# Splitting the setup-fill semaphore by engine and making Pool wait for all of its own fills in a raw Bass cross-attention kernel

A Trainium2 kernel in raw Bass, reviewed for correctness before it was run.

## The reference

~~~python
import numpy as np
import jax
import jax.numpy as jnp
def _softmax(x, axis=-1):
    return jax.nn.softmax(x, axis=axis)
def _gelu(x):
    return jax.nn.gelu(x, approximate=True)
def _silu(x):
    return jax.nn.silu(x)
def _sigmoid(x):
    return jax.nn.sigmoid(x)
def _layernorm(x, axis=-1, eps=1e-05):
    m = jnp.mean(x, axis=axis, keepdims=True)
    v = jnp.var(x, axis=axis, keepdims=True)
    return (x - m) / jnp.sqrt(v + eps)
def _scatter_add(tgt, idx, src, axis=0):
    return tgt.at[idx].add(src)
def _segment_sum(src, seg, n):
    return jax.ops.segment_sum(src, seg, n)
kernel_name = 'mk_xattn_seq_d1_seqx_r8_c16d22'
def setup_inputs(seed: int=0):
    np.random.seed(seed)
    _w = jnp.asarray
    def _rec_inputs():
        import jax
        import jax.numpy as jnp
        _rk = jax.random.key(seed)
        x = -0.0002928 + 1 * jax.random.normal(jax.random.fold_in(_rk, 1), (128, 64, 128), jnp.float32)
        _lenS = 64 - jax.random.randint(jax.random.fold_in(_rk, 7), (128,), 0, max(1, 64 // 4) + 1, jnp.int32)
        _lenS2 = 64 - jax.random.randint(jax.random.fold_in(_rk, 8), (128,), 0, max(1, 64 // 4) + 1, jnp.int32)
        _ctx_1024P = jax.random.normal(jax.random.fold_in(_rk, 11), (128, 16, 128), jnp.float32)
        _ctx_1024c = jax.random.dirichlet(jax.random.fold_in(_rk, 511), 0.3 * jnp.ones((16,), jnp.float32), (128, 64))
        _ctx_1024t = jnp.einsum('bsk,bkd->bsd', _ctx_1024c, _ctx_1024P)
        _ctx_1024t = _ctx_1024t * jax.lax.rsqrt(jnp.mean(jnp.square(_ctx_1024t)) + 1e-12) * 0.953939
        ctx_1024 = -1.39393e-06 + 0.999914 * (_ctx_1024t + 0.3 * jax.random.normal(jax.random.fold_in(_rk, 611), (128, 64, 128), jnp.float32))
        _validS = jnp.arange(64)[None, :] < _lenS[:, None]
        _validS2 = jnp.arange(64)[None, :] < _lenS2[:, None]
        _causal = jnp.tril(jnp.ones((64, 64), dtype=bool))
        mask_BxS2_ff1 = jnp.where(jnp.ones((128, 64), dtype=bool), 1.0, 0.0).astype(jnp.float32)
        return (x, ctx_1024, mask_BxS2_ff1)
    x, ctx_1024, mask_BxS2_ff1 = _rec_inputs()
    def _L0_xattn_setup():
        import jax, jax.numpy as jnp
        import numpy as np
        B, SEG, MEM, MODEL, H, D = (8, 64, 64, 128, 16, 64)
        TOT = SEG + MEM
        W_SCALE = 0.03
        key = jax.random.key(seed)
        ks = jax.random.split(key, 10)
        return {'x': jax.random.normal(ks[0], (B, SEG, MODEL), jnp.float32), 'mem': jax.random.normal(ks[1], (B, MEM, MODEL), jnp.float32), 'att_mask': jnp.ones((B, SEG), jnp.float32), 'w_q': jax.random.normal(ks[2], (MODEL, H * D), jnp.float32) * W_SCALE, 'w_k': jax.random.normal(ks[3], (MODEL, H * D), jnp.float32) * W_SCALE, 'w_v': jax.random.normal(ks[4], (MODEL, H * D), jnp.float32) * W_SCALE, 'w_r': jax.random.normal(ks[5], (MODEL, H * D), jnp.float32) * W_SCALE, 'mlp_w': jax.random.normal(ks[6], (H * D, MODEL), jnp.float32) * W_SCALE, 'u1': jax.random.normal(ks[7], (1, H, 1, D), jnp.float32), 'u2': jax.random.normal(ks[8], (1, H, 1, D), jnp.float32), 'R': jax.random.normal(ks[9], (TOT, MODEL), jnp.float32), 'ln_gamma': jnp.ones((MODEL,), jnp.float32), 'ln_beta': jnp.zeros((MODEL,), jnp.float32)}
    _L0_xattn_all = _L0_xattn_setup()
    _L0_xattn_in = {k: v for k, v in _L0_xattn_all.items() if k in ('w_q', 'w_k', 'w_v', 'w_r', 'mlp_w', 'u1', 'u2', 'R', 'ln_gamma', 'ln_beta')}
    del _L0_xattn_all
    return {'x': x, 'ctx_1024': ctx_1024, 'mask_BxS2_ff1': mask_BxS2_ff1, 'L0_xattn_w_q': _L0_xattn_in['w_q'], 'L0_xattn_w_k': _L0_xattn_in['w_k'], 'L0_xattn_w_v': _L0_xattn_in['w_v'], 'L0_xattn_w_r': _L0_xattn_in['w_r'], 'L0_xattn_mlp_w': _L0_xattn_in['mlp_w'], 'L0_xattn_u1': _L0_xattn_in['u1'], 'L0_xattn_u2': _L0_xattn_in['u2'], 'L0_xattn_R': _L0_xattn_in['R'], 'L0_xattn_ln_gamma': _L0_xattn_in['ln_gamma'], 'L0_xattn_ln_beta': _L0_xattn_in['ln_beta']}
def reference(x, ctx_1024, mask_BxS2_ff1, L0_xattn_w_q, L0_xattn_w_k, L0_xattn_w_v, L0_xattn_w_r, L0_xattn_mlp_w, L0_xattn_u1, L0_xattn_u2, L0_xattn_R, L0_xattn_ln_gamma, L0_xattn_ln_beta):
    import jax
    import jax.numpy as jnp
    def _L0_xattn_ref(x, mem, att_mask, w_q, w_k, w_v, w_r, mlp_w, u1, u2, R, ln_gamma, ln_beta):
        import jax, jax.numpy as jnp
        import numpy as np
        B, SEG, MEM, MODEL, H, D = (8, 64, 64, 128, 16, 64)
        TOT = SEG + MEM
        W_SCALE = 0.03
        h = jnp.concatenate([mem, x], axis=1)
        b, seg_len, model = x.shape
        total = h.shape[1]
        mem_len = total - seg_len
        nh, d = (u1.shape[1], u1.shape[3])
        q = (x @ w_q).reshape(b, nh, seg_len, d)
        k = (h @ w_k).reshape(b, nh, total, d)
        v = (h @ w_v).reshape(b, nh, total, d)
        r = (R[-total:] @ w_r).reshape(1, nh, total, d)
        ac = jnp.einsum('bhid,bhjd->bhij', q + u1, k)
        bd = jnp.einsum('bhid,bhjd->bhij', q + u2, r)
        i_idx = jnp.arange(seg_len)[:, None]
        j_idx = jnp.arange(total)[None, :]
        shift_idx = (j_idx - i_idx + seg_len - 1) % total
        bd = bd[:, :, i_idx, shift_idx]
        s = ac + bd
        causal = j_idx - i_idx <= mem_len
        s = jnp.where(causal, s, 0.0) / d ** 0.5
        s = jnp.where(s == 0.0, -jnp.inf, s)
        p = jax.nn.softmax(s, axis=-1)
        p = p * att_mask[:, None, :, None]
        att = (p @ v).reshape(b, seg_len, nh * d)
        out = att @ mlp_w
        y = out + x
        mu = jnp.mean(y, axis=-1, keepdims=True)
        var = jnp.mean((y - mu) ** 2, axis=-1, keepdims=True)
        return (y - mu) / jnp.sqrt(var + 1e-05) * ln_gamma + ln_beta
    x = _L0_xattn_ref(x, ctx_1024, mask_BxS2_ff1, L0_xattn_w_q, L0_xattn_w_k, L0_xattn_w_v, L0_xattn_w_r, L0_xattn_mlp_w, L0_xattn_u1, L0_xattn_u2, L0_xattn_R, L0_xattn_ln_gamma, L0_xattn_ln_beta)
    return x
_drawn_inputs = setup_inputs
def setup_inputs(seed=0):
    import zlib
    import numpy as np
    out = dict(_drawn_inputs(seed))
    spreads = {'L0_xattn_ln_gamma': (1.0, 0.2), 'L0_xattn_ln_beta': (0.0, 0.1)}
    factors = {'L0_xattn_w_q': 8.0,
     'L0_xattn_w_k': 3.731,
     'L0_xattn_w_r': 4.312,
     'L0_xattn_u1': 3.956,
     'L0_xattn_u2': 4.707,
     'L0_xattn_R': 4.326}
    for name, (base, spread) in spreads.items():
        noise = np.random.default_rng([zlib.crc32(name.encode()), seed]).standard_normal(out[name].shape)
        drawn = base * np.exp(spread * noise) if base else spread * noise
        out[name] = jnp.asarray(drawn.astype(out[name].dtype))
    for name, factor in factors.items():
        out[name] = (out[name] * factor).astype(out[name].dtype)
    return out
~~~

## The kernel before

This version failed with a data race:

~~~text
RaceCondition: Serialization hazard (Pool instruction with Q7 core 4 writing SBUF partitions 64-79 then Pool instruction with Q7 core 0 writing SBUF partitions 64-79): the earlier instruction is Pool instruction #12 and engine Pool is only synchronized with Pool instructions through #8 when the current instruction issues; two Q7 cores both reading, or both writing, the same 16 SBUF partitions at the same time can corrupt data and hang the Pool engine (seen on trn2 hardware). Make the Pool engine wait for the earlier instruction's completion before it issues the current one.
Earlier instruction:
I-758 :  PL Memset out=[dt.float32@q_diag1_set:[[4096, 128], [1, 4096]]] mode=Const constant=0  update:S[fills_done]++1
Current instruction:
I-762 :  PL TensorCopy out=[dt.float32@r_diag_set+16512:[[256, 64], [1, 128]]] in=[dt.float32@rT_set+131072:[[2048, 64], [1, 128]]]  update:S[diag_ready]++1
~~~

~~~python
from contextlib import ExitStack
import concourse.bass as bass
from concourse import mybir
def xattn_program(nc, x, h, mask, w_q, w_k, w_v, w_r, mlp_w, u1, u2, R, gamma, beta, out):
    F32, F32R = mybir.dt.float32, mybir.dt.float32r
    ALU = mybir.AluOpType
    ACT = mybir.ActivationFunctionType
    AX = mybir.AxisListType
    B, SEG, MODEL = x.shape
    TOT = h.shape[1]
    NH, D = u1.shape
    XR, HR = SEG // NH, TOT // NH
    NB = NH * D // D
    NC = NB // 2
    PAIRS = B // 2
    HP = PAIRS // 2
    GP = 4
    GROUPS = PAIRS // GP
    BANK = 512
    HALF = 64
    SHRINK = 2.0**-40
    EXP_SCALE = -(1.0 / SHRINK) / D**0.5
    EPS = 1e-5
    WIN = TOT + SEG
    TOKENS = [("tokens", k) for k in range(3)]
    FOLD = [("fold", k) for k in range(4)]
    POSVAL = []
    for k in range(16):
        POSVAL += [("pos", (k % XR, k // XR)), ("val", (k // 2, k % 2))]
    KEYS = [[("key", (g, c)) for c in range(NC)] + [("query", (g, c)) for c in range(NC // 2)] for g in range(2)]
    NEXT = TOKENS + FOLD + POSVAL + KEYS[0]
    OUT = [("out", 0)]
    PROLOGUE = [NEXT]
    LAG_T, LAG_V = 2, 3
    SLOTS = GROUPS + LAG_V
    def spread(last):
        slots = [[] for _ in range(SLOTS)]
        for k, job in enumerate(KEYS[1]):
            slots[k // 2].append(job)
        if not last:
            slots[6] += TOKENS[:2]
            slots[7] += TOKENS[2:] + FOLD[:3]
            rest = FOLD[3:] + POSVAL + KEYS[0]
            for k, job in enumerate(rest):
                slots[8 + k * (SLOTS - 8) // len(rest)].append(job)
        slots[-1] += OUT
        return slots
    BODY, LAST = spread(False), spread(True)
    ON_ACT = ("tokens", "fold", "val", "key", "query")
    ON_DVE = ("tokens", "fold", "pos", "key", "query", "out")
    def count(slots, kinds, end=None):
        return sum(k in kinds for k, _ in sum(slots, [])[:end])
    ALL = ON_ACT + ON_DVE
    PRO_JOBS, BODY_JOBS = count(PROLOGUE, ALL), count(BODY, ALL)
    PRO_ACT, BODY_ACT = count(PROLOGUE, ON_ACT), count(BODY, ON_ACT)
    PRO_DVE, BODY_DVE = count(PROLOGUE, ON_DVE), count(BODY, ON_DVE)
    RINGS = 4
    assert BODY_JOBS % RINGS == 0
    PRO_BANK = -PRO_JOBS % RINGS
    def jobs_before(n):
        return 0 if isinstance(n, int) and n < 0 else n * BODY_JOBS + PRO_JOBS
    def act_before(n):
        return 0 if isinstance(n, int) and n < 0 else n * BODY_ACT + PRO_ACT
    def dve_before(n):
        return 0 if isinstance(n, int) and n < 0 else n * BODY_DVE + PRO_DVE
    def numbered(slots, first_bank=0):
        at, result = 0, []
        for jobs in slots:
            result.append([(at + k, (first_bank + at + k) % RINGS, *job) for k, job in enumerate(jobs)])
            at += len(jobs)
        return result
    with ExitStack() as ctx:
        def sb(name, shape, dt=F32):
            return ctx.enter_context(nc.sbuf_tensor(name, shape, dt))
        def sem(name):
            return ctx.enter_context(nc.semaphore(name))
        wq = sb("wq", [128, NC * 128])
        wqT = sb("wqT", [128, NC, MODEL])
        wk_hi, wk_lo = sb("wk_hi", [128, NC * 128], F32R), sb("wk_lo", [128, NC * 128], F32R)
        wv_hi, wv_lo = sb("wv_hi", [128, NC * 128], F32R), sb("wv_lo", [128, NC * 128], F32R)
        mlp = sb("mlp", [128, NC, MODEL])
        rT = sb("rT", [128, NH * TOT])
        r_diag = sb("r_diag", [128, 2 * TOT])
        fold_hi, fold_lo = sb("fold_hi", [128, NB * TOT + SEG], F32R), sb("fold_lo", [128, NB * TOT + SEG], F32R)
        u2r = sb("u2r", [128, WIN])
        gamma_b, beta_b = sb("gamma_b", [128, MODEL]), sb("beta_b", [128, MODEL])
        ident = sb("ident", [128, 128])
        u1s, u2T = sb("u1s", [128, NH]), sb("u2T", [128, NH])
        mask_i = sb("mask_i", [128, PAIRS])
        power, epsilon = sb("power", [128, XR]), sb("epsilon", [128, XR])
        u1_head = sb("u1_head", [128, 1])
        x_tok, h_tok = sb("x_tok", [128, XR * MODEL]), sb("h_tok", [128, HR * MODEL])
        x_res = sb("x_res", [128, XR * MODEL])
        xT = sb("xT", [128, XR * B])
        xT_hi, xT_lo = sb("xT_hi", [128, XR * B], F32R), sb("xT_lo", [128, XR * B], F32R)
        hT_hi, hT_lo = sb("hT_hi", [128, HR * B], F32R), sb("hT_lo", [128, HR * B], F32R)
        kT = [sb(f"kT{g}", [128, HP * TOT]) for g in range(2)]
        q_diag = [sb(f"q_diag{g}", [128, HP * 128]) for g in range(2)]
        pos_out = [sb(f"pos_out{k}", [128, BANK]) for k in range(4)]
        val_out = [sb(f"val_out{k}", [128, BANK]) for k in range(4)]
        pos_in = [sb(f"pos_in{k}", [128, GP * TOT]) for k in range(4)]
        val_in = [sb(f"val_in{k}", [128, 2, GP, D]) for k in range(4)]
        prob = [sb(f"prob{k}", [128, GP * TOT]) for k in range(4)]
        probT = [sb(f"probT{k}", [128, GP, 128]) for k in range(2)]
        least = sb("least", [128, 4, GP])
        shift = sb("shift", [128, 4, GP])
        total = sb("total", [128, 4, GP])
        inverse = sb("inverse", [128, 4, GP])
        weight = sb("weight", [128, 4, GP])
        attT = sb("attT", [128, NC, XR, B])
        y = sb("y", [128, XR * MODEL])
        stats, mean_var = sb("stats", [128, XR, 6]), sb("mean_var", [128, XR, 2])
        rstd = sb("rstd", [128, XR])
        psum = ctx.enter_context(nc.psum_tensor("psum", [128, 8, BANK], F32))
        score_bank = [psum[:, k, :] for k in range(2)]
        prob_bank = psum[:, 2, :]
        att_bank = psum[:, 3, :]
        job_bank = [psum[:, 4 + k, :] for k in range(RINGS)]
        pos_dram = nc.dram_tensor("pos_dram", (NH, B, SEG * TOT), F32, kind="Internal").ap()
        val_dram = nc.dram_tensor("val_dram", (NH, B, TOT * D), F32, kind="Internal").ap()
        u2r_dram = nc.dram_tensor("u2r_dram", (1, NH * TOT), F32, kind="Internal").ap()
        wk_raw, wv_raw, wr_raw = (kT[0][:, k * 1024:(k + 1) * 1024] for k in range(3))
        R_tok = kT[0][:, 3072:3200]
        u1_rows, u2_rows = kT[0][0:NH, 3200:3328], kT[0][0:NH, 3328:3456]
        mask_tok = kT[0][:, 3456:3520]
        wr_twice = kT[1][:, 0:2048]
        RT = kT[1][:, 2048:2176]
        u2r_row = kT[1][0:1, 0:NH * TOT]
        setup_loaded = sem("setup_loaded")
        gammas_loaded = sem("gammas_loaded")
        ident_zero, ident_ready = sem("ident_zero"), sem("ident_ready")
        fills_done = sem("fills_done")
        weights_high, weights_split = sem("weights_high"), sem("weights_split")
        setup_products, setup_copied = sem("setup_products"), sem("setup_copied")
        u2r_stored = sem("u2r_stored")
        x_loaded, h_loaded, u2r_loaded, res_loaded = sem("x_loaded"), sem("h_loaded"), sem("u2r_loaded"), sem("res_loaded")
        diag_ready, u1_ready = sem("diag_ready"), sem("u1_ready")
        job_done, job_act, job_dve = sem("job_done"), sem("job_act"), sem("job_dve")
        pos_stored, val_stored = [sem(f"pos_stored{k}") for k in range(4)], [sem(f"val_stored{k}") for k in range(4)]
        pos_loaded, val_loaded = [sem(f"pos_loaded{k}") for k in range(4)], [sem(f"val_loaded{k}") for k in range(4)]
        scores_done, scores_added, scores_marked = sem("scores_done"), sem("scores_added"), sem("scores_marked")
        least_done, shift_done, exp_done = sem("least_done"), sem("shift_done"), sem("exp_done")
        inverse_done, weight_done, prob_done = sem("inverse_done"), sem("weight_done"), sem("prob_done")
        transposed, probT_done, values_done = sem("transposed"), sem("probT_done"), sem("values_done")
        att_act, att_dve = sem("att_act"), sem("att_dve")
        stats_done, aggr_done = sem("stats_done"), sem("aggr_done")
        norm_steps, y_stored = sem("norm_steps"), sem("y_stored")
        NORM_STEPS = 6
        SETUP_LOADS = 11
        x_rows = x.rearrange("b s m -> b (s m)")
        h_rows = h.rearrange("b s m -> b (s m)")
        out_rows = out.rearrange("b s m -> b (s m)")
        def rows(array, n, width):
            return array[:, bass.ds(n * width, width)]
        def key_cols(g, half, c, e):
            view = kT[g][HALF * half:HALF * (half + 1), :].rearrange("k (p t c e) -> k p t c e", t=HR, c=NC, e=2)
            return view[:, :, :, c, e].rearrange("k p t -> k t p")
        def query_cols(g, half, cc, f):
            view = q_diag[g][HALF * half:HALF * (half + 1), :].rearrange(
                "k (p z s c q f) -> k p z s c q f", z=2, s=XR, c=NC // 2, q=2, f=2)
            return view[:, :, half, :, cc, :, f].rearrange("k p s q -> k q s p")
        def att_cols(g, half, f):
            b = HALF * half + GP * g
            return attT[HALF * f:HALF * (f + 1), :, :, b:b + GP].rearrange("k a s b -> k b s a")
        def att_from(half, f):
            view = att_bank[HALF * half:HALF * (half + 1), 0:GP * SEG].rearrange("k (b s a f) -> k b s a f", b=GP, s=XR, f=2)
            return view[:, :, :, :, f]
        def window(tile, width, start, step):
            return bass.AP(tile[:, :].tensor, start, [[width, 128], [step, 4], [1, TOT]])
        block = ctx.enter_context(nc.Block())
        @block.sync
        def _(sp):
            loads = [
                (wq[:, :], w_q), (wk_raw, w_k), (wv_raw, w_v), (wr_raw, w_r),
                (mlp[:, :, :], mlp_w.rearrange("(c p) m -> p c m", p=128)), (R_tok, R),
                (u1_rows[:, 0:D], u1), (u1_rows[:, D:2 * D], u1), (u2_rows[:, 0:D], u2), (u2_rows[:, D:2 * D], u2),
                (mask_tok, mask),
            ]
            for dst, src in loads:
                sp.dma_start(dst, src).then_inc(setup_loaded, 16)
            sp.dma_start(gamma_b[:, :], gamma.partition_broadcast(128)).then_inc(gammas_loaded, 16)
            sp.dma_start(beta_b[:, :], beta.partition_broadcast(128)).then_inc(gammas_loaded, 16)
            sp.sem_inc(y_stored, 16)
            def load_tokens(n):
                sp.dma_start(x_tok[:, :], rows(x_rows, n, XR * MODEL)).then_inc(x_loaded, 16)
                sp.dma_start(h_tok[:, :], rows(h_rows, n, HR * MODEL)).then_inc(h_loaded, 16)
            def load_u2r(n):
                sp.dma_start(u2r[:, 0:TOT], u2r_dram[0:1, bass.ds(n * TOT, TOT)].partition_broadcast(128)).then_inc(u2r_loaded, 16)
            def store_jobs(n, slots, jobs):
                for at, _, kind, what in jobs:
                    if kind == "pos":
                        s, ag = what
                        k = s + XR * ag
                        sp.wait_ge(job_dve, dve_before(n) + count(slots, ON_DVE, at + 1))
                        dst = pos_dram[bass.ds(n + 1, 1), :, (16 * s + 4 * ag) * TOT:(16 * s + 4 * ag + 4) * TOT]
                        sp.dma_start(dst.rearrange("o b c -> (o b) c"), pos_out[k % 4][:, :]).then_inc(pos_stored[k % 4], 16)
                    if kind == "val":
                        t, vh = what
                        k = 2 * t + vh
                        sp.wait_ge(job_act, act_before(n) + count(slots, ON_ACT, at + 1))
                        dst = val_dram[bass.ds(n + 1, 1), :, k * BANK:(k + 1) * BANK]
                        sp.dma_start(dst.rearrange("o b c -> (o b) c"), val_out[k % 4][:, :]).then_inc(val_stored[k % 4], 16)
            def load_pos(n, g):
                for half in range(2):
                    b = HALF * half + GP * g
                    src = pos_dram[bass.ds(n, 1), b:b + GP, :].rearrange("o p (i j) -> (o i) p j", j=TOT)
                    dst = pos_in[g % 4][HALF * half:HALF * (half + 1), :].rearrange("i (p j) -> i p j", j=TOT)
                    sp.dma_start(dst, src).then_inc(pos_loaded[g % 4], 16)
            def load_val(n, g):
                for half in range(2):
                    if half == 1 and g == GROUPS - 1:
                        sp.wait_ge(scores_added, n * GROUPS + g)
                    b = HALF * half + GP * g
                    src = val_dram[bass.ds(n, 1), b:b + GP, :].rearrange("o p (j d) -> (o j) p d", d=D)
                    sp.dma_start(val_in[g % 4][:, half, :, :], src).then_inc(val_loaded[g % 4], 16)
            load_tokens(0)
            sp.wait_ge(setup_copied, 3)
            sp.dma_start(u2r_dram, u2r_row).then_inc(u2r_stored, 16)
            sp.wait_ge(u2r_stored, 16)
            load_u2r(0)
            store_jobs(-1, PROLOGUE, numbered(PROLOGUE, PRO_BANK)[0])
            for k in range(4):
                sp.wait_ge(pos_stored[k], 64)
            for g in range(3):
                load_pos(0, g)
            def head(n, last):
                if not last:
                    load_tokens(n + 1)
                    load_u2r(n + 1)
                sp.dma_start(x_res[:, :], rows(x_rows, n, XR * MODEL)).then_inc(res_loaded, 16)
                for k in range(4):
                    sp.wait_ge(val_stored[k], n * 64 + 64)
                slots = LAST if last else BODY
                for slot, jobs in enumerate(numbered(slots)):
                    if slot + 3 < GROUPS:
                        if slot >= 1:
                            sp.wait_ge(scores_added, n * GROUPS + slot)
                        load_pos(n, slot + 3)
                    if slot < GROUPS:
                        if slot >= 4:
                            sp.wait_ge(values_done, n * GROUPS + (slot - 3))
                        load_val(n, slot)
                    store_jobs(n, slots, jobs)
                if not last:
                    for k in range(4):
                        sp.wait_ge(pos_stored[k], n * 64 + 128)
                    for g in range(3):
                        load_pos(n + 1, g)
                sp.wait_ge(norm_steps, n * NORM_STEPS + NORM_STEPS)
                sp.dma_start(rows(out_rows, n, XR * MODEL), y[:, :]).then_inc(y_stored, 16)
            with sp.Fori(0, NH - 1) as n:
                head(n, False)
            head(NH - 1, True)
            sp.wait_ge(y_stored, 16 * (NH + 1))
        @block.gpsimd
        def _(pool):
            nc.gpsimd.memset(ident[:, :], 0.0).then_inc(ident_zero, 1)
            pool.wait_ge(ident_zero, 1)
            nc.gpsimd.affine_select(out=ident[:, :], in_=ident[:, :], compare_op=ALU.not_equal, fill=1.0, base=0,
                                    pattern=[[-1, 128]], channel_multiplier=1).then_inc(ident_ready, 1)
            nc.gpsimd.memset(r_diag[:, :], 0.0).then_inc(fills_done, 1)
            nc.gpsimd.memset(power[:, :], -0.5)
            nc.gpsimd.memset(epsilon[:, :], EPS).then_inc(fills_done, 1)
            for g in range(2):
                nc.gpsimd.memset(q_diag[g][:, :], 0.0).then_inc(fills_done, 1)
            def fill_diag(n):
                nc.gpsimd.tensor_copy(r_diag[0:HALF, 0:TOT], rT[0:HALF, bass.ds(n * TOT, TOT)])
                nc.gpsimd.tensor_copy(r_diag[HALF:, TOT:], rT[HALF:, bass.ds(n * TOT, TOT)]).then_inc(diag_ready, 1)
            def fill_u1(n):
                nc.gpsimd.tensor_copy(u1_head[:, :], u1s[:, bass.ds(n, 1)]).then_inc(u1_ready, 1)
            pool.wait_ge(setup_copied, 2)
            pool.wait_ge(fills_done, 4)
            fill_diag(0)
            fill_u1(0)
            def head(n, last):
                for g in range(GROUPS):
                    if g == 4 and not last:
                        fill_diag(n + 1)
                    if g == 10 and not last:
                        fill_u1(n + 1)
                    pool.wait_ge(weight_done, n * GROUPS + (g + 1))
                    p = prob[g % 4][:, :].rearrange("k (p j) -> k p j", j=TOT)
                    nc.gpsimd.tensor_tensor(p, p, weight[:, g % 4, :].unsqueeze(2).to_broadcast([128, GP, TOT]),
                                            ALU.mult).then_inc(prob_done, 1)
                y3 = y[:, :].rearrange("b (s m) -> b s m", m=MODEL)
                def step(k, instruction):
                    instruction.then_inc(norm_steps, 1)
                    if k < NORM_STEPS:
                        pool.wait_ge(norm_steps, n * NORM_STEPS + k)
                pool.wait_ge(aggr_done, n + 1)
                step(1, nc.gpsimd.tensor_tensor(rstd[:, :], mean_var[:, :, 1], epsilon[:, :], ALU.add))
                step(2, nc.gpsimd.tensor_tensor(rstd[:, :], rstd[:, :], power[:, :], ALU.pow))
                step(3, nc.gpsimd.tensor_tensor(y3, y3, mean_var[:, :, 0].unsqueeze(2).to_broadcast([128, XR, MODEL]), ALU.subtract))
                step(4, nc.gpsimd.tensor_tensor(y3, y3, rstd[:, :].unsqueeze(2).to_broadcast([128, XR, MODEL]), ALU.mult))
                pool.wait_ge(gammas_loaded, 32)
                step(5, nc.gpsimd.tensor_tensor(y3, y3, gamma_b[:, :].unsqueeze(1).to_broadcast([128, XR, MODEL]), ALU.mult))
                step(6, nc.gpsimd.tensor_tensor(y3, y3, beta_b[:, :].unsqueeze(1).to_broadcast([128, XR, MODEL]), ALU.add))
            with pool.Fori(0, NH - 1) as n:
                head(n, False)
            head(NH - 1, True)
        @block.scalar
        def _(act):
            act.wait_ge(setup_products, 1)
            for k in range(2):
                nc.scalar.activation(wqT[:, 4 * k:4 * k + 4, :], psum[:, k, :].rearrange("k (c m) -> k c m", c=4), ACT.Copy)
            nc.scalar.activation(RT, psum[:, 2, 0:128], ACT.Copy)
            nc.scalar.activation(u1s[:, :], psum[:, 2, 128:144], ACT.Copy, scale=SHRINK)
            nc.scalar.activation(u2T[:, :], psum[:, 2, 144:160], ACT.Copy)
            for half in range(2):
                last = nc.scalar.activation(mask_i[HALF * half:HALF * (half + 1), :],
                                            psum[0:SEG, 2, 160 + HALF * half:160 + HALF * (half + 1)], ACT.Copy)
            last.then_inc(setup_copied, 1)
            act.wait_ge(setup_products, 2)
            for k in range(4):
                dst = rT[:, :].rearrange("k (x b) -> k x b", b=NB)[:, :, 4 * k:4 * k + 4]
                last = nc.scalar.activation(dst, psum[:, 4 + k, :].rearrange("k (b x) -> k x b", b=4), ACT.Copy)
            last.then_inc(setup_copied, 1)
            act.wait_ge(setup_products, 3)
            for k in range(4):
                last = nc.scalar.activation(u2r_row[:, k * BANK:(k + 1) * BANK], psum[0:1, k, :], ACT.Copy, scale=SHRINK)
            last.then_inc(setup_copied, 1)
            def copy_jobs(n, slots, jobs):
                for at, bank, kind, what in jobs:
                    if kind not in ON_ACT:
                        continue
                    ps = job_bank[bank]
                    act.wait_ge(job_done, jobs_before(n) + (at + 1))
                    if kind == "tokens" and what == 0:
                        nc.scalar.activation(xT[:, :], ps, ACT.Copy)
                        last = nc.scalar.activation(xT_hi[:, :], ps, ACT.Copy)
                    if kind == "tokens" and what > 0:
                        last = nc.scalar.activation(hT_hi[:, (what - 1) * BANK:what * BANK], ps, ACT.Copy)
                    if kind == "fold":
                        last = nc.scalar.activation(fold_hi[:, what * BANK:(what + 1) * BANK], ps, ACT.Copy, scale=SHRINK)
                    if kind == "val":
                        k = 2 * what[0] + what[1]
                        if not isinstance(n, int) or n >= 0 or k >= 4:
                            act.wait_ge(val_stored[k % 4], (n + 1) * 64 + 16 * (k // 4))
                        last = nc.scalar.activation(val_out[k % 4][:, :], ps, ACT.Copy)
                    if kind == "key":
                        g, c = what
                        src = ps.rearrange("k (t z p) -> k t z p", t=HR, z=2)
                        for half in range(2):
                            last = nc.scalar.activation(key_cols(g, half, c, 0), src[0:HALF, :, half, :], ACT.Copy)
                    if kind == "query":
                        g, cc = what
                        if isinstance(n, int) and n < 0:
                            act.wait_ge(fills_done, 7)
                        act.wait_ge(u1_ready, n + (2 - g))
                        src = ps.rearrange("k (q s z p) -> k q s z p", q=2, s=XR, z=2)
                        for half in range(2):
                            last = nc.scalar.activation(query_cols(g, half, cc, 0), src[0:HALF, :, :, half, :], ACT.Identity,
                                                        bias=u1_head[0:HALF, :], scale=SHRINK)
                    last.then_inc(job_act, 1)
            copy_jobs(-1, PROLOGUE, numbered(PROLOGUE, PRO_BANK)[0])
            def head(n, last):
                slots = LAST if last else BODY
                for slot, jobs in enumerate(numbered(slots)):
                    g = slot - LAG_T
                    if 0 <= g < GROUPS:
                        act.wait_ge(transposed, n * GROUPS + (g + 1))
                        if g >= 2:
                            act.wait_ge(values_done, n * GROUPS + (g - 1))
                        nc.scalar.activation(probT[g % 2][:, :, :], prob_bank.rearrange("j (p i) -> j p i", p=GP),
                                             ACT.Copy).then_inc(probT_done, 1)
                    g = slot - LAG_V
                    if g >= 0:
                        act.wait_ge(values_done, n * GROUPS + (g + 1))
                        if g == 0:
                            act.wait_ge(job_done, jobs_before(n))
                        for f in range(2):
                            last_copy = nc.scalar.activation(att_cols(g, 0, f), att_from(0, f), ACT.Copy)
                        last_copy.then_inc(att_act, 1)
                    copy_jobs(n, slots, jobs)
                    g = slot
                    if g < GROUPS:
                        act.wait_ge(shift_done, n * GROUPS + (g + 1))
                        for p in range(GP):
                            e = prob[g % 4][:, p * TOT:(p + 1) * TOT]
                            last_exp = nc.scalar.activation(e, e, ACT.Exp, bias=shift[:, g % 4, p:p + 1], scale=EXP_SCALE,
                                                            accum_out=total[:, g % 4, p:p + 1])
                        last_exp.then_inc(exp_done, 1)
            with act.Fori(0, NH - 1) as n:
                head(n, False)
            head(NH - 1, True)
        @block.vector
        def _(dve):
            nc.vector.memset(fold_hi[:, NB * TOT:].bitcast(F32), 0.0).then_inc(fills_done, 1)
            nc.vector.memset(fold_lo[:, NB * TOT:].bitcast(F32), 0.0).then_inc(fills_done, 1)
            nc.vector.memset(u2r[:, TOT:], -1.0).then_inc(fills_done, 1)
            dve.wait_ge(setup_loaded, 16 * SETUP_LOADS)
            nc.vector.tensor_copy(wr_twice.rearrange("m (b z d) -> m b z d", z=2, d=D),
                                  wr_raw.rearrange("m (b d) -> m b d", d=D).unsqueeze(2).to_broadcast([128, NB, 2, D])).then_inc(weights_high, 1)
            nc.vector.tensor_copy(wk_hi[:, :], wk_raw).then_inc(weights_high, 1)
            nc.vector.tensor_copy(wv_hi[:, :], wv_raw).then_inc(weights_high, 1)
            dve.wait_ge(weights_high, 3)
            nc.vector.tensor_tensor(wk_lo[:, :], wk_raw, wk_hi[:, :].bitcast(F32), ALU.subtract)
            nc.vector.tensor_tensor(wv_lo[:, :], wv_raw, wv_hi[:, :].bitcast(F32), ALU.subtract).then_inc(weights_split, 1)
            def copy_jobs(n, slots, jobs):
                for at, bank, kind, what in jobs:
                    if kind not in ON_DVE:
                        continue
                    ps = job_bank[bank]
                    dve.wait_ge(job_done, jobs_before(n) + (at + 1))
                    if kind in ("tokens", "fold"):
                        dve.wait_ge(job_act, act_before(n) + count(slots, ON_ACT, at + 1))
                    if kind == "tokens" and what == 0:
                        last = nc.vector.tensor_tensor(xT_lo[:, :], ps, xT_hi[:, :].bitcast(F32), ALU.subtract)
                    if kind == "tokens" and what > 0:
                        part = slice((what - 1) * BANK, what * BANK)
                        last = nc.vector.tensor_tensor(hT_lo[:, part], ps, hT_hi[:, part].bitcast(F32), ALU.subtract)
                    if kind == "fold":
                        part = slice(what * BANK, (what + 1) * BANK)
                        last = nc.vector.scalar_tensor_tensor(out=fold_lo[:, part], in0=ps, scalar=SHRINK,
                                                              in1=fold_hi[:, part].bitcast(F32), op0=ALU.mult, op1=ALU.subtract)
                    if kind == "pos":
                        s, ag = what
                        k = s + XR * ag
                        if k == 0:
                            dve.wait_ge(u2r_loaded, (n + 1) * 16 + 16)
                        if not isinstance(n, int) or n >= 0 or k >= 4:
                            dve.wait_ge(pos_stored[k % 4], (n + 1) * 64 + 16 * (k // 4))
                        last = nc.vector.tensor_tensor(pos_out[k % 4][:, :].rearrange("b (a j) -> b a j", j=TOT),
                                                       ps.rearrange("b (a j) -> b a j", j=TOT),
                                                       window(u2r, WIN, SEG - 1 - 16 * s - 4 * ag, -1), ALU.add)
                    if kind == "key":
                        g, c = what
                        src = ps.rearrange("k (t z p) -> k t z p", t=HR, z=2)
                        for half in range(2):
                            last = nc.vector.tensor_copy(key_cols(g, half, c, 1), src[HALF:, :, half, :])
                    if kind == "query":
                        g, cc = what
                        dve.wait_ge(u1_ready, n + (2 - g))
                        if isinstance(n, int) and n < 0:
                            dve.wait_ge(fills_done, 7)
                        src = ps.rearrange("k (q s z p) -> k q s z p", q=2, s=XR, z=2)
                        for half in range(2):
                            last = nc.vector.tensor_scalar(query_cols(g, half, cc, 1), src[HALF:, :, :, half, :], SHRINK,
                                                           u1_head[HALF:, :], ALU.mult, ALU.add)
                    if kind == "out":
                        dve.wait_ge(res_loaded, n * 16 + 16)
                        dve.wait_ge(y_stored, n * 16 + 16)
                        last = nc.vector.tensor_tensor(y[:, :], ps, x_res[:, :], ALU.add)
                    last.then_inc(job_dve, 1)
            copy_jobs(-1, PROLOGUE, numbered(PROLOGUE, PRO_BANK)[0])
            def row_weights(n, g):
                dve.wait_ge(exp_done, n * GROUPS + (g + 1))
                nc.vector.reciprocal(inverse[:, g % 4, :], total[:, g % 4, :]).then_inc(inverse_done, 1)
                dve.wait_ge(inverse_done, n * GROUPS + (g + 1))
                nc.vector.tensor_tensor(weight[:, g % 4, :], inverse[:, g % 4, :], mask_i[:, GP * g:GP * (g + 1)],
                                        ALU.mult).then_inc(weight_done, 1)
            def head(n, last):
                slots = LAST if last else BODY
                for slot, jobs in enumerate(numbered(slots)):
                    g = slot
                    if g < GROUPS:
                        s = prob[g % 4][:, :]
                        s3 = s.rearrange("k (p j) -> k p j", j=TOT)
                        dve.wait_ge(scores_done, n * GROUPS + (g + 1))
                        dve.wait_ge(pos_loaded[g % 4], n * 128 + 32 * (g // 4 + 1))
                        if g >= 4:
                            dve.wait_ge(transposed, n * GROUPS + (g - 3))
                        nc.vector.tensor_tensor(s, score_bank[g % 2], pos_in[g % 4][:, :], ALU.add).then_inc(scores_added, 1)
                        dve.wait_ge(scores_added, n * GROUPS + (g + 1))
                        nc.vector.scalar_tensor_tensor(out=s, in0=s, scalar=0.0, in1=s, op0=ALU.is_equal,
                                                       op1=ALU.subtract).then_inc(scores_marked, 1)
                        dve.wait_ge(scores_marked, n * GROUPS + (g + 1))
                        nc.vector.tensor_reduce(least[:, g % 4, :], s3, AX.X, ALU.min).then_inc(least_done, 1)
                        dve.wait_ge(least_done, n * GROUPS + (g + 1))
                        nc.vector.tensor_scalar(shift[:, g % 4, :], least[:, g % 4, :], -EXP_SCALE, None, ALU.mult).then_inc(shift_done, 1)
                    if 1 <= slot <= GROUPS:
                        row_weights(n, slot - 1)
                    g = slot - LAG_V
                    if g >= 0:
                        dve.wait_ge(values_done, n * GROUPS + (g + 1))
                        if g == 0:
                            dve.wait_ge(job_done, jobs_before(n))
                        for f in range(2):
                            last_copy = nc.vector.tensor_copy(att_cols(g, 1, f), att_from(1, f))
                        last_copy.then_inc(att_dve, 1)
                    copy_jobs(n, slots, jobs)
                dve.wait_ge(job_dve, dve_before(n) + count(slots, ON_DVE))
                for s in range(XR):
                    last_stats = nc.vector.bn_stats(stats[:, s, :], y[:, s * MODEL:(s + 1) * MODEL])
                last_stats.then_inc(stats_done, 1)
                dve.wait_ge(fills_done, 7)
                dve.wait_ge(stats_done, n + 1)
                for s in range(XR):
                    last_aggr = nc.vector.bn_aggr(mean_var[:, s, :], stats[:, s, :])
                last_aggr.then_inc(aggr_done, 1)
            with dve.Fori(0, NH - 1) as n:
                head(n, False)
            head(NH - 1, True)
        @block.tensor
        def _(pe):
            def product(dst, lhs, rhs):
                nc.tensor.matmul(dst, lhs[0], rhs[0], start=True, stop=False)
                nc.tensor.matmul(dst, lhs[0], rhs[1], start=False, stop=False)
                return nc.tensor.matmul(dst, lhs[1], rhs[0], start=False, stop=True)
            pe.wait_ge(setup_loaded, 16 * SETUP_LOADS)
            pe.wait_ge(ident_ready, 1)
            for c in range(NC):
                nc.tensor.transpose(psum[:, c // 4, 128 * (c % 4):128 * (c % 4 + 1)], wq[:, 128 * c:128 * (c + 1)], ident[:, :])
            nc.tensor.transpose(psum[:, 2, 0:128], R_tok, ident[:, :])
            nc.tensor.transpose(psum[:, 2, 128:144], u1_rows, ident[0:NH, 0:NH])
            nc.tensor.transpose(psum[:, 2, 144:160], u2_rows, ident[0:NH, 0:NH])
            nc.tensor.transpose(psum[0:SEG, 2, 160:288], mask_tok, ident[:, :]).then_inc(setup_products, 1)
            pe.wait_ge(setup_copied, 1)
            pe.wait_ge(weights_high, 1)
            for b in range(NB):
                last = nc.tensor.matmul(psum[:, 4 + b // 4, 128 * (b % 4):128 * (b % 4 + 1)], wr_twice[:, 128 * b:128 * (b + 1)],
                                        RT, start=True, stop=True)
            last.then_inc(setup_products, 1)
            pe.wait_ge(setup_copied, 2)
            for n in range(NH):
                last = nc.tensor.matmul(psum[0:1, n // 4, 128 * (n % 4):128 * (n % 4 + 1)], u2T[0:D, n:n + 1],
                                        rT[0:D, n * TOT:(n + 1) * TOT], start=True, stop=True)
            last.then_inc(setup_products, 1)
            pe.wait_ge(weights_split, 1)
            pe.wait_ge(fills_done, 7)
            x_parts = xT_hi, xT_lo
            h_parts = hT_hi, hT_lo
            def do_jobs(n, slots, jobs):
                order = sum(slots, [])
                for at, bank, kind, what in jobs:
                    ps = job_bank[bank]
                    if at >= RINGS:
                        pe.wait_ge(job_act, act_before(n) + count(slots, ON_ACT, at - RINGS + 1)) \
                            if count(slots, ON_ACT, at - RINGS + 1) else None
                        pe.wait_ge(job_dve, dve_before(n) + count(slots, ON_DVE, at - RINGS + 1)) \
                            if count(slots, ON_DVE, at - RINGS + 1) else None
                    def copied(job):
                        end = order.index(job) + 1
                        pe.wait_ge(job_act, act_before(n) + count(slots, ON_ACT, end))
                        pe.wait_ge(job_dve, dve_before(n) + count(slots, ON_DVE, end))
                    if kind == "tokens":
                        src = x_tok if what == 0 else h_tok
                        pe.wait_ge(x_loaded if what == 0 else h_loaded, (n + 1) * 16 + 16)
                        first = 0 if what == 0 else 4 * (what - 1)
                        for k in range(4):
                            last = nc.tensor.transpose(ps[:, 128 * k:128 * (k + 1)], src[:, 128 * (first + k):128 * (first + k + 1)],
                                                       ident[:, :])
                    if kind == "fold":
                        pe.wait_ge(diag_ready, (n + 1) + 1)
                        for q in range(2):
                            last = nc.tensor.matmul(ps[:, 256 * q:256 * (q + 1)], wqT[:, 2 * what + q, :], r_diag[:, :],
                                                    start=True, stop=True)
                    if kind == "pos":
                        s, ag = what
                        if what == (0, 0):
                            copied(FOLD[-1])
                        start = 4 * ag * TOT + SEG - 1 - 16 * s - 4 * ag
                        last = product(ps.rearrange("b (a j) -> b a j", j=TOT),
                                       [part[:, s * B:(s + 1) * B] for part in x_parts],
                                       [window(part, NB * TOT + SEG, start, TOT - 1) for part in (fold_hi, fold_lo)])
                    if kind == "val":
                        t, vh = what
                        last = product(ps, [part[:, t * B:(t + 1) * B] for part in h_parts],
                                       [part[:, vh * BANK:(vh + 1) * BANK] for part in (wv_hi, wv_lo)])
                    if kind == "key":
                        g, c = what
                        last = product(ps.rearrange("k (t z p) -> k t z p", t=HR, z=2),
                                       [part[:, c * 128:(c + 1) * 128] for part in (wk_hi, wk_lo)],
                                       [part[:, :].rearrange("m (t z p) -> m t z p", t=HR, z=2)[:, :, :, HP * g:HP * (g + 1)]
                                        for part in h_parts])
                    if kind == "query":
                        g, cc = what
                        for q in range(2):
                            last = nc.tensor.matmul(ps[:, 256 * q:256 * (q + 1)].rearrange("k (s z p) -> k s z p", s=XR, z=2),
                                                    wq[:, (2 * cc + q) * 128:(2 * cc + q + 1) * 128],
                                                    xT[:, :].rearrange("m (s z p) -> m s z p", s=XR, z=2)[:, :, :, HP * g:HP * (g + 1)],
                                                    start=True, stop=True)
                    if kind == "out":
                        pe.wait_ge(att_act, n * GROUPS + GROUPS)
                        pe.wait_ge(att_dve, n * GROUPS + GROUPS)
                        for s in range(XR):
                            for c in range(NC):
                                last = nc.tensor.matmul(ps[:, MODEL * s:MODEL * (s + 1)], attT[:, c, s, :], mlp[:, c, :],
                                                        start=(c == 0), stop=(c == NC - 1))
                    last.then_inc(job_done, 1)
            do_jobs(-1, PROLOGUE, numbered(PROLOGUE, PRO_BANK)[0])
            def head(n, last):
                slots = LAST if last else BODY
                pe.wait_ge(job_act, act_before(n))
                pe.wait_ge(job_dve, dve_before(n))
                for slot, jobs in enumerate(numbered(slots)):
                    g = slot
                    if g < GROUPS:
                        half = g * GP // HP
                        if g * GP == HP:
                            end = sum(slots, []).index(KEYS[1][-1]) + 1
                            pe.wait_ge(job_act, act_before(n) + count(slots, ON_ACT, end))
                            pe.wait_ge(job_dve, dve_before(n) + count(slots, ON_DVE, end))
                        if g >= 2:
                            pe.wait_ge(scores_added, n * GROUPS + (g - 1))
                        for k in range(GP):
                            p = GP * g - HP * half + k
                            last_mm = nc.tensor.matmul(score_bank[g % 2][:, k * TOT:(k + 1) * TOT],
                                                       q_diag[half][:, 128 * p:128 * (p + 1)],
                                                       kT[half][:, TOT * p:TOT * (p + 1)], start=True, stop=True)
                        last_mm.then_inc(scores_done, 1)
                    g = slot - LAG_T
                    if 0 <= g < GROUPS:
                        pe.wait_ge(prob_done, n * GROUPS + (g + 1))
                        if g >= 1:
                            pe.wait_ge(probT_done, n * GROUPS + g)
                        for k in range(GP):
                            last_mm = nc.tensor.transpose(prob_bank[:, 128 * k:128 * (k + 1)], prob[g % 4][:, TOT * k:TOT * (k + 1)],
                                                          ident[:, :])
                        last_mm.then_inc(transposed, 1)
                    g = slot - LAG_V
                    if g >= 0:
                        pe.wait_ge(probT_done, n * GROUPS + (g + 1))
                        pe.wait_ge(val_loaded[g % 4], n * 128 + 32 * (g // 4 + 1))
                        if g >= 1:
                            pe.wait_ge(att_act, n * GROUPS + g)
                            pe.wait_ge(att_dve, n * GROUPS + g)
                        for k in range(GP):
                            for z in range(2):
                                last_mm = nc.tensor.matmul(att_bank[HALF * z:HALF * (z + 1), SEG * k:SEG * (k + 1)],
                                                           val_in[g % 4][:, z, k, :], probT[g % 2][:, k, SEG * z:SEG * (z + 1)],
                                                           start=True, stop=True)
                        last_mm.then_inc(values_done, 1)
                    do_jobs(n, slots, jobs)
            with pe.Fori(0, NH - 1) as n:
                head(n, False)
            head(NH - 1, True)
_NAMES = ["x", "h", "mask", "w_q", "w_k", "w_v", "w_r", "mlp_w", "u1", "u2", "R", "gamma", "beta"]
def kernel(x, ctx_1024, mask_BxS2_ff1, L0_xattn_w_q, L0_xattn_w_k, L0_xattn_w_v, L0_xattn_w_r, L0_xattn_mlp_w,
           L0_xattn_u1, L0_xattn_u2, L0_xattn_R, L0_xattn_ln_gamma, L0_xattn_ln_beta):
    import numpy as np
    import concourse.bacc as bacc
    from concourse import mybir
    from concourse.bass_utils import run_bass_kernel_spmd
    x = np.asarray(x)
    heads, d = L0_xattn_u1.shape[1], L0_xattn_u1.shape[3]
    given = [x, np.concatenate([np.asarray(ctx_1024), x], axis=1), mask_BxS2_ff1, L0_xattn_w_q, L0_xattn_w_k,
             L0_xattn_w_v, L0_xattn_w_r, L0_xattn_mlp_w, np.reshape(L0_xattn_u1, (heads, d)),
             np.reshape(L0_xattn_u2, (heads, d)), L0_xattn_R, L0_xattn_ln_gamma, L0_xattn_ln_beta]
    nc = bacc.Bacc("TRN2", target_bir_lowering=False, num_devices=1)
    arrays, args = {}, []
    for name, a in zip(_NAMES, given):
        a = np.ascontiguousarray(a)
        arrays[f"in_{name}"] = a
        args.append(nc.dram_tensor(f"in_{name}", a.shape, mybir.dt.from_np(a.dtype), kind="ExternalInput").ap())
    args.append(nc.dram_tensor("out", x.shape, mybir.dt.from_np(x.dtype), kind="ExternalOutput").ap())
    xattn_program(nc, *args)
    result = run_bass_kernel_spmd(nc, [arrays], core_ids=[0])
    return result.results[0]["out"]
~~~

## The change

The kernel computes a 16-head relative-position cross-attention with output projection, residual and layernorm, using hand-written semaphores across five engine streams. The shared counter `fills_done`, which both Pool and the Vector engine raised, becomes `pool_fills` (five Pool memsets, `power` now counted too) and `dve_fills` (three Vector memsets). Pool waits for all five of its own fills before it copies the first head's `r_diag` blocks, so the half-partition copies start only after every full-partition memset has landed. The other engines wait on whichever counter covers the buffers they use.

~~~diff
--- before.py
+++ after.py
@@ -128,9 +128,9 @@
         u2r_row = kT[1][0:1, 0:NH * TOT]
         setup_loaded = sem("setup_loaded")
         gammas_loaded = sem("gammas_loaded")
         ident_zero, ident_ready = sem("ident_zero"), sem("ident_ready")
-        fills_done = sem("fills_done")
+        pool_fills, dve_fills = sem("pool_fills"), sem("dve_fills")
         weights_high, weights_split = sem("weights_high"), sem("weights_split")
         setup_products, setup_copied = sem("setup_products"), sem("setup_copied")
         u2r_stored = sem("u2r_stored")
         x_loaded, h_loaded, u2r_loaded, res_loaded = sem("x_loaded"), sem("h_loaded"), sem("u2r_loaded"), sem("res_loaded")
@@ -257,20 +257,20 @@
             nc.gpsimd.memset(ident[:, :], 0.0).then_inc(ident_zero, 1)
             pool.wait_ge(ident_zero, 1)
             nc.gpsimd.affine_select(out=ident[:, :], in_=ident[:, :], compare_op=ALU.not_equal, fill=1.0, base=0,
                                     pattern=[[-1, 128]], channel_multiplier=1).then_inc(ident_ready, 1)
-            nc.gpsimd.memset(r_diag[:, :], 0.0).then_inc(fills_done, 1)
-            nc.gpsimd.memset(power[:, :], -0.5)
-            nc.gpsimd.memset(epsilon[:, :], EPS).then_inc(fills_done, 1)
+            nc.gpsimd.memset(r_diag[:, :], 0.0).then_inc(pool_fills, 1)
+            nc.gpsimd.memset(power[:, :], -0.5).then_inc(pool_fills, 1)
+            nc.gpsimd.memset(epsilon[:, :], EPS).then_inc(pool_fills, 1)
             for g in range(2):
-                nc.gpsimd.memset(q_diag[g][:, :], 0.0).then_inc(fills_done, 1)
+                nc.gpsimd.memset(q_diag[g][:, :], 0.0).then_inc(pool_fills, 1)
             def fill_diag(n):
                 nc.gpsimd.tensor_copy(r_diag[0:HALF, 0:TOT], rT[0:HALF, bass.ds(n * TOT, TOT)])
                 nc.gpsimd.tensor_copy(r_diag[HALF:, TOT:], rT[HALF:, bass.ds(n * TOT, TOT)]).then_inc(diag_ready, 1)
             def fill_u1(n):
                 nc.gpsimd.tensor_copy(u1_head[:, :], u1s[:, bass.ds(n, 1)]).then_inc(u1_ready, 1)
             pool.wait_ge(setup_copied, 2)
-            pool.wait_ge(fills_done, 4)
+            pool.wait_ge(pool_fills, 5)
             fill_diag(0)
             fill_u1(0)
             def head(n, last):
                 for g in range(GROUPS):
@@ -344,9 +344,9 @@
                             last = nc.scalar.activation(key_cols(g, half, c, 0), src[0:HALF, :, half, :], ACT.Copy)
                     if kind == "query":
                         g, cc = what
                         if isinstance(n, int) and n < 0:
-                            act.wait_ge(fills_done, 7)
+                            act.wait_ge(pool_fills, 5)
                         act.wait_ge(u1_ready, n + (2 - g))
                         src = ps.rearrange("k (q s z p) -> k q s z p", q=2, s=XR, z=2)
                         for half in range(2):
                             last = nc.scalar.activation(query_cols(g, half, cc, 0), src[0:HALF, :, :, half, :], ACT.Identity,
@@ -384,11 +384,11 @@
                 head(n, False)
             head(NH - 1, True)
         @block.vector
         def _(dve):
-            nc.vector.memset(fold_hi[:, NB * TOT:].bitcast(F32), 0.0).then_inc(fills_done, 1)
-            nc.vector.memset(fold_lo[:, NB * TOT:].bitcast(F32), 0.0).then_inc(fills_done, 1)
-            nc.vector.memset(u2r[:, TOT:], -1.0).then_inc(fills_done, 1)
+            nc.vector.memset(fold_hi[:, NB * TOT:].bitcast(F32), 0.0).then_inc(dve_fills, 1)
+            nc.vector.memset(fold_lo[:, NB * TOT:].bitcast(F32), 0.0).then_inc(dve_fills, 1)
+            nc.vector.memset(u2r[:, TOT:], -1.0).then_inc(dve_fills, 1)
             dve.wait_ge(setup_loaded, 16 * SETUP_LOADS)
             nc.vector.tensor_copy(wr_twice.rearrange("m (b z d) -> m b z d", z=2, d=D),
                                   wr_raw.rearrange("m (b d) -> m b d", d=D).unsqueeze(2).to_broadcast([128, NB, 2, D])).then_inc(weights_high, 1)
             nc.vector.tensor_copy(wk_hi[:, :], wk_raw).then_inc(weights_high, 1)
@@ -431,9 +431,9 @@
                     if kind == "query":
                         g, cc = what
                         dve.wait_ge(u1_ready, n + (2 - g))
                         if isinstance(n, int) and n < 0:
-                            dve.wait_ge(fills_done, 7)
+                            dve.wait_ge(pool_fills, 5)
                         src = ps.rearrange("k (q s z p) -> k q s z p", q=2, s=XR, z=2)
                         for half in range(2):
                             last = nc.vector.tensor_scalar(query_cols(g, half, cc, 1), src[HALF:, :, :, half, :], SHRINK,
                                                            u1_head[HALF:, :], ALU.mult, ALU.add)
@@ -482,9 +482,9 @@
                 dve.wait_ge(job_dve, dve_before(n) + count(slots, ON_DVE))
                 for s in range(XR):
                     last_stats = nc.vector.bn_stats(stats[:, s, :], y[:, s * MODEL:(s + 1) * MODEL])
                 last_stats.then_inc(stats_done, 1)
-                dve.wait_ge(fills_done, 7)
+                dve.wait_ge(dve_fills, 3)
                 dve.wait_ge(stats_done, n + 1)
                 for s in range(XR):
                     last_aggr = nc.vector.bn_aggr(mean_var[:, s, :], stats[:, s, :])
                 last_aggr.then_inc(aggr_done, 1)
@@ -516,9 +516,10 @@
                 last = nc.tensor.matmul(psum[0:1, n // 4, 128 * (n % 4):128 * (n % 4 + 1)], u2T[0:D, n:n + 1],
                                         rT[0:D, n * TOT:(n + 1) * TOT], start=True, stop=True)
             last.then_inc(setup_products, 1)
             pe.wait_ge(weights_split, 1)
-            pe.wait_ge(fills_done, 7)
+            pe.wait_ge(pool_fills, 5)
+            pe.wait_ge(dve_fills, 3)
             x_parts = xT_hi, xT_lo
             h_parts = hT_hi, hT_lo
             def do_jobs(n, slots, jobs):
                 order = sum(slots, [])
~~~

## The check

The check is the build for the chip, then a run in the instruction-level simulator with its race detector on. The run must end, and the outputs must be finite and agree with the reference within bounds. The ways it can end:

A. it passes
B. a data race: two accesses to the same memory (SBUF, PSUM or DRAM) that nothing orders, a PSUM bank conflict among them
C. a semaphore race: a wait that different increments can meet, or an increment or clear that is not ordered with a wait and can change what the wait sees
D. deadlock or hang: instructions wait on each other for ever, whether the build finds the cycle, the simulator stops, or the run times out
E. NaN or inf turns up in an output or on the way
F. wrong values: finite, but they differ from the reference by more than the check allows
G. a read of memory that was never written or still holds another tile's data, or an access out of bounds
H. the build refuses the kernel: no space, an operand or instruction that the hardware rules do not allow, or a check of the builder such as low-precision accumulation
I. the chip stops the program with an error

## The review, before the run

**New counters.** `pool_fills` is raised by `r_diag`, `power`, `epsilon` and two `q_diag` memsets, which is 5. `dve_fills` is raised by `fold_hi`, `fold_lo` and `u2r`, which is 3. Every wait asks for exactly 5 or 3 and each counter has one producing engine, so no mixture of increments can satisfy a wait early. The reported pair, the `q_diag1` memset and the second `r_diag` copy, is now ordered by `pool.wait_ge(pool_fills, 5)`.

**Consumers of the fills.**
- ACT and DVE query copies wait `pool_fills` 5 in the prologue, before writing into the zeroed `q_diag`.
- PE waits for both counters before any job. The `u2r` tail reaches later readers through `job_done`.
- `power` and `epsilon` are read only by Pool, after its own wait.

**Other counts.**
- `SETUP_LOADS` is 11 and the list holds 11 loads.
- The prologue has 3+4+32+12 = 51 jobs and the body has 12+51+1 = 64, divisible by 4. `PRO_BANK` is 1, so the rings line up.
- `u1_ready` needs `n + (2 - g)`: 1 in the prologue, then n+1 and n+2. `fill_u1(n + 1)` supplies n+2.
- `diag_ready` needs n+2 in body n, supplied at g == 4.
- `y_stored` starts at 16 and ends at 16*(NH+1).
- No wait in these chains lacks its increment.

**Buffer reuse.** `u1_head` is rewritten at g == 10, after `weight_done` n*16+10, and the second-half queries sit in slots 4 and 5. `r_diag` is rewritten at g == 4, long after the previous head's folds. Both look ordered.

**Pool against Pool, the least trusted area.** The earlier message counts Q7 cores from the instruction's start partition: the copy starting at partition 64 has core 0 on partitions 64-79. A 128-partition instruction has core 4 there. The Trainium skill (GPSIMD Engine Reference) says consecutive Pool instructions are no barrier between cores. Every switch between a 128-partition Pool instruction and the upper-half copy therefore needs a wait on completion.

- `fill_diag(0)`, lower copy then upper copy: partitions 0-63 then 64-127, no shared partitions, safe.
- `fill_diag(0)` then `fill_u1(0)`: the upper copy has core 0 reading `rT` and writing `r_diag` on partitions 64-79. The next instruction, `nc.gpsimd.tensor_copy(u1_head[:, :], u1s[:, bass.ds(n, 1)])`, spans 128 partitions, so core 4 reads and writes 64-79. The upper copy raises `diag_ready`, but Pool never waits on it. Core 4 was idle during the upper copy, so nothing delays it.
- In the loop, the g == 3 `tensor_tensor` on `prob` covers 128 partitions and raises `prob_done`. At g == 4 `fill_diag(n + 1)` is issued before any further wait. Core 4 may still be writing 64-79 when core 0 takes them, which is the reported pattern with `prob` in place of `q_diag1`.
- After that `fill_diag`, the wait for `weight_done` n*16+5 comes from the DVE and does not depend on `diag_ready`. The g == 4 multiply is unordered against the upper copy too.

The addresses differ in all these pairs, so ordinary overlap does not matter. The rule concerns two cores both reading, or both writing, the same 16 partitions at once. The edit closes the pair before the upper copy and leaves the one directly after it open. The detector should stop at `fill_u1(0)`, the very next Pool instruction.

**Build and numerics.** The allocations, operands and arithmetic are unchanged from a version that built and simulated up to the first `fill_diag`. The additions are one more semaphore, one more increment (on the `power` memset) and a few changed or added waits.

Chances: A 4%, B 91%, C 2%, D 1%, E 0.5%, F 0.5%, G 0.5%, H 0.3%, I 0.2%.

Forecast: B

## The result

The version failed with a data race.

~~~text
RaceCondition: Serialization hazard (Pool instruction with Q7 core 0 reading SBUF partitions 64-79 then Pool instruction with Q7 core 4 reading SBUF partitions 64-79): the earlier instruction is Pool instruction #14 and engine Pool is only synchronized with Pool instructions through #12 when the current instruction issues; two Q7 cores both reading, or both writing, the same 16 SBUF partitions at the same time can corrupt data and hang the Pool engine (seen on trn2 hardware). Make the Pool engine wait for the earlier instruction's completion before it issues the current one.
Earlier instruction:
I-762 :  PL TensorCopy out=[dt.float32@r_diag_set+16512:[[256, 64], [1, 128]]] in=[dt.float32@rT_set+131072:[[2048, 64], [1, 128]]]  update:S[diag_ready]++1
Current instruction:
I-763 :  PL TensorCopy out=[dt.float32@u1_head_set:[[1, 128], [1, 1]]] in=[dt.float32@u1s_set:[[16, 128], [1, 1]]]  update:S[u1_ready]++1
~~~

## The repair

A later version passed the same check. Against the failing version:

~~~diff
--- before.py
+++ after.py
@@ -266,6 +266,7 @@
             def fill_diag(n):
                 nc.gpsimd.tensor_copy(r_diag[0:HALF, 0:TOT], rT[0:HALF, bass.ds(n * TOT, TOT)])
                 nc.gpsimd.tensor_copy(r_diag[HALF:, TOT:], rT[HALF:, bass.ds(n * TOT, TOT)]).then_inc(diag_ready, 1)
+                pool.wait_ge(diag_ready, n + 1)
             def fill_u1(n):
                 nc.gpsimd.tensor_copy(u1_head[:, :], u1s[:, bass.ds(n, 1)]).then_inc(u1_ready, 1)
             pool.wait_ge(setup_copied, 2)
@@ -275,6 +276,7 @@
             def head(n, last):
                 for g in range(GROUPS):
                     if g == 4 and not last:
+                        pool.wait_ge(prob_done, n * GROUPS + g)
                         fill_diag(n + 1)
                     if g == 10 and not last:
                         fill_u1(n + 1)
~~~

## Which parts matter

Each of these was run through the same check:

- only the part of the repair at lines 269 to 269 (from `def fill_u1(n):`) of the failing version: failed with a data race, as before
- only the part of the repair at lines 278 to 278 (from `fill_diag(n + 1)`) of the failing version: failed with a data race, as before

## Why

**The fault.** Two adjacent Pool instructions touch the same 16 SBUF partitions from different Q7 cores, and nothing makes Pool wait between them. At setup Pool runs `fill_diag(0)` and then `fill_u1(0)`. The last copy of `fill_diag` is `nc.gpsimd.tensor_copy(r_diag[HALF:, TOT:], rT[HALF:, bass.ds(n * TOT, TOT)]).then_inc(diag_ready, 1)`. It starts at partition 64, and the message puts Q7 core 0 on partitions 64-79 for it. `fill_u1` copies `u1s` to `u1_head` over 128 partitions, and the message puts core 4 on 64-79 there.

The upper copy raises `diag_ready`, but only PE waited on it, so Pool had no record that the copy had finished. The Trainium skill (GPSIMD Engine Reference) states that a core may begin the next Pool instruction while other cores are still on the previous one.

**The numbers in the message.** In Pool order, the five memsets `r_diag`, `power`, `epsilon`, `q_diag0` and `q_diag1` are followed by the lower copy, the upper copy and the `u1_head` copy. The first message calls the `q_diag1` memset #12, so `r_diag` is #8, the lower copy #13, the upper copy #14 and the `u1_head` copy #15.

`pool.wait_ge(pool_fills, 5)` synchronizes Pool through #12, which is the number the second message prints. The old wait, `fills_done` at 4, could be met by three DVE memsets and the first Pool one. That fits the "through #8" of the first message. The edit closed that pair and left the next one open.

**The same hazard inside the loop.** At `g == 4` the upper copy follows the 128-partition `prob` multiply of g = 3. Only the lower copy stands between them, and Pool does not wait there, because `fill_diag(n + 1)` is issued before the next `weight_done` wait. After `fill_diag(n + 1)` comes the g = 4 multiply, and its wait on `weight_done` does not depend on `diag_ready`.

**The repair.**
- `pool.wait_ge(diag_ready, n + 1)` at the end of `fill_diag` orders the upper copy before whatever Pool issues next: the `u1_head` copy at setup and the g = 4 multiply in the loop. The count is right: after `fill_diag(m)` the semaphore has been raised m + 1 times.
- `pool.wait_ge(prob_done, n * GROUPS + g)` orders the g = 3 multiply before the copies. With g = 4 it asks for 16n + 4, the number of multiplies issued by then.

Each part was run alone, and each run ended in a data race, so both are needed. With only the second part, the setup pair is unchanged. With only the first part, the g = 3 multiply against the upper copy is still open. The messages of those two runs are not printed, so which pair each stopped on is inferred from the code.

Both lines cure the fault rather than silence the check. They make Pool wait for the earlier instruction's completion, which is what the message asks. For this hazard the lower copy needs no wait of its own, because on partitions 0-63 it uses the same cores as a 128-partition instruction.

**Not settled.** No run isolates the pair of the upper copy and the g = 4 multiply.

## On a chip

The harm is possible: the tool message says that two Q7 cores both reading, or both writing, the same 16 partitions at once can corrupt data and hang the Pool engine, and that this was seen on trn2 hardware. The skill page on GPSIMD supports the overlap itself, since consecutive Pool instructions do not order the cores. This kernel was not run on a chip.

## The review in hindsight

The review was right, in both the letter and the pair. The deciding step was to take the core assignment from the earlier message ("The earlier message counts Q7 cores from the instruction's start partition") and apply it to every switch between a 128-partition Pool instruction and the upper-half copy, instead of only to the pair that had been reported. It then noted that "The upper copy raises `diag_ready`, but Pool never waits on it", which is the missing wait that the first repair line adds.

It also named the two loop pairs, the g = 3 multiply before `fill_diag(n + 1)` and the g = 4 multiply after it. The partial runs bear out that the loop mattered: the `diag_ready` wait alone still raced.

One step is inferred rather than shown: "Core 4 was idle during the upper copy, so nothing delays it". The message shows core 0 on 64-79; that core 4 had no share in the upper copy is inferred from counting cores from the start partition. The conclusion does not need it, since consecutive Pool instructions do not order the cores.

## What to carry to other kernels

When a race report names two Pool instructions whose start partitions differ, list every pair of Pool instructions with different start partitions that use the same partitions, adjacent or with other Pool instructions between them, loop bodies included, and check that Pool waits for the earlier one's completion before it issues the later. Here fixing the reported pair alone moved the report to the next pair. A semaphore that an instruction raises orders only the engines that wait on it, directly or through a later semaphore of an engine that did, so check that an engine which needs its own earlier instruction finished has a wait that covers it, or an explicit drain, too.
